# A change to a kernel

A Trainium2 kernel in raw Bass. Each change is traced through the code before it is run; then its result is given, and at the end why.

## The inputs

From the reference program:

~~~python
kernel_name = 'mk_adj_preln_d4_adj_r2_318d94'
~~~

The reference program's inputs, by name, type and shape:

~~~text
x: float32 [2048, 128]
adj: float32 [2048, 2048]
L1_gnn_W: float32 [128, 256]
L1_gnn_b: float32 [128]
L2_gnn_conv_w: float32 [7, 128, 128]
L2_gnn_conv_b: float32 [7, 128]
L2_gnn_pool_w: float32 [3, 128]
L2_gnn_bn_g: float32 [7, 128]
L2_gnn_bn_b: float32 [7, 128]
L3_gnn_weight: float32 [256, 128]
~~~

## The kernel

This version passes the check below. Parts that the changes do not touch are left out, as marked.

~~~python
import concourse.bass as bass
from concourse import mybir
from contextlib import ExitStack
F32 = mybir.dt.float32
F16 = mybir.dt.float16
BF16 = mybir.dt.bfloat16
I32 = mybir.dt.int32
U32 = mybir.dt.uint32
ALU = mybir.AluOpType
ACT = mybir.ActivationFunctionType
AX = mybir.AxisListType
P = 128
N0 = 2048
NL = [N0 >> l for l in range(4)]
TL = [n // P for n in NL]
QL = [max(1, n // 512) for n in NL]
CW = [min(512, n) for n in NL]
# ... lines 18 to 22 left out
GL = [0, 1, 2, 3, 2, 1, 0]
RANKS_BEFORE = {3: 2, 4: 1, 5: 0}
class Banks:
# ... lines 26 to 28 left out
        self.at = {}
        self.turn = {"aux": 0}
    def plan(self, stage, n, banks=None):
        for i in range(n):
            b = banks[i % len(banks)] if banks else 4 + self.turn["aux"] % 4
            if not banks:
                self.turn["aux"] += 1
            self.at[(stage, i)] = (b, self.count[b])
            self.count[b] += 1
    def bank(self, stage, i=0):
        return self.at[(stage, i)][0]
    def wait_free(self, pe, stage, i=0):
        b, nth = self.at[(stage, i)]
        if nth:
            pe.wait_ge(self.free[b], nth)
    def filled(self, ins, stage, i=0):
        ins.then_inc(self.full[self.at[(stage, i)][0]], 1)
    def wait_full(self, eng, stage, i=0):
        b, nth = self.at[(stage, i)]
        eng.wait_ge(self.full[b], nth + 1)
    def read(self, ins, stage, i=0):
        ins.then_inc(self.free[self.at[(stage, i)][0]], 1)
    def wait_read(self, eng, stage, i=0):
        b, nth = self.at[(stage, i)]
        eng.wait_ge(self.free[b], nth + 1)
class Steps:
    def __init__(self, eng, sem):
        self.eng, self.sem, self.n = eng, sem, 0
    def did(self, ins):
        ins.then_inc(self.sem, 1)
        self.n += 1
    def settle(self):
        self.eng.wait_ge(self.sem, self.n)
def graph_stack_kernel(nc, x, adj, sage_w, sage_b, conv_w, conv_b, pool_w, bn_g, bn_b, cat_w, out, debug=None):
    ctx = ExitStack()
    with ctx:
        def sb(name, shape, dt=F32):
            return ctx.enter_context(nc.sbuf_tensor(name, shape, dt))
        sems = {}
        def sem(name):
            if name not in sems:
                sems[name] = ctx.enter_context(nc.semaphore(name))
            return sems[name]
# ... lines 72 to 76 left out
        big = sb("big", [P, 32768])
        mid = sb("mid", [P, 14336])
        def view(base, kb, shape, dt=F32):
            size = 1
            for n in shape:
                size *= n
            words = size * (4 if dt in (F32, I32, U32) else 2) // 4
            a = base[:, int(kb * 256):int(kb * 256) + words]
            if dt != F32:
                a = a.bitcast(dt)
            if len(shape) == 2:
                a = a.rearrange("p (a b) -> p a b", a=shape[0])
            return a
# ... lines 90 to 97 left out
        aT = {1: view(mid, 0, [8, NL[1]]), 2: view(mid, 40, [4, NL[2]]), 3: view(mid, 48, [2, NL[3]])}
# ... lines 99 to 122 left out
        dn_row = {0: view(mid, 40, [N0]), 1: view(mid, 32, [NL[1]]), 2: view(mid, 52, [NL[2]]),
                  3: view(big, 127, [NL[3]])}
        sel_l = [view(big, 32 * j, [16, 1024], F16) for j in range(2)]
        sel_b = [[view(big, 64 + 8 * s + 4 * j, [16, P], F16) for j in range(2)] for s in range(3)]
        g_ring = [view(big, 88 + 8 * s, [N0]) for s in range(3)]
        b_ring = [[view(big, 112 + 8 * s + 4 * j, [N0], F16) for j in range(2)] for s in range(2)]
        gst = [view(big, 96 + 4 * s, [1024]) for s in range(2)]
        bst = [view(big, 104 + 4 * s, [1024]) for s in range(2)]
        nst = [view(big, 88 + 4 * s, [1024]) for s in range(2)]
        zTs = view(big, 112, [1024])
        ys = view(big, 116, [8, P])
        xin = view(big, 120, [1024])
# ... lines 135 to 140 stand in the diff
        xs_s = view(big, 116, [4, P])
        rank_row = {0: view(mid, 50, [N0], F16), 1: view(mid, 48, [NL[1]], F16), 2: view(big, 114, [NL[2]], F16)}
        rank_diag = view(mid, 55, [4, P], F16)
        up_hot = {0: [view(mid, 40 + 4 * s, [N0], F16) for s in range(2)],
                  1: [view(big, 116 + 2 * s, [NL[1]], F16) for s in range(2)],
                  2: [view(big, 116 + 2 * s, [NL[2]], F16) for s in range(2)]}
        feat2 = view(big, 124, [NL[2]])
        feat3 = view(big, 126, [NL[3]])
        def lsel(l):
            return view(big, 64, [TL[l], NL[l + 1]]), view(big, 80, [TL[l], NL[l + 1]])
        ident = sb("ident", [P, P])
        ident16 = sb("ident16", [P, P], F16)
        plus_s = sb("plus_s", [P, P], F16)
        minus_s = sb("minus_s", [P, P], F16)
        ones = sb("ones", [P, P])
# ... lines 156 to 161 stand in the diff
        cols = sb("cols", [P, 24])
        rnorm = sb("rnorm", [P, 6])
        stats = sb("stats", [P, 16, 6])
# ... lines 165 to 175 stand in the diff
        vals = sb("vals", [P, 16])
        rank = [sb(f"rank{l}", [P, TL[l]]) for l in range(3)]
        perm = [sb(f"perm{l}", [P, TL[l] // 2], I32) for l in range(3)]
        permf = sb("permf", [P, 8])
# ... lines 180 to 185 stand in the diff
        bk.plan("msg", 4, accs)
        bk.plan("adjT", 64)
        bk.plan("csum", 1)
# ... lines 189 to 191 left out
        bk.plan("dnrow0", 4)
        bk.plan("out1", 4)
        bk.plan("hT2", 4)
# ... lines 195 to 208 stand in the diff
        for rt in range(4):
            bk.plan(f"selL0_{rt}", 4)
        bk.plan("selB0_0", 4)
        for c in range(8):
# ... lines 213 to 218 left out
            else:
                if c < 7:
                    bk.plan(f"selB0_{c + 1}", 4)
                for half in range(2):
                    bk.plan(f"sel0_{c}_{half}", 1, [2 * (c % 2) + half])
# ... lines 224 to 232 stand in the diff
                for rt in range(TL[l + 1]):
                    bk.plan(f"selL{l}_{rt}", QL[l])
                    bk.plan(f"selB{l}_{rt}", QL[l])
                for c in range(TL[l + 1]):
                    bk.plan(f"sel{l}_{c}", 1, [c % 4])
# ... lines 238 to 248 left out
        levels, down, up, convs = range(4), (1, 2), (2, 1, 0), range(7)
        signals = {
            "ln_mv": [(s, 16) for s in range(4)], "ln_std": [(s, 4) for s in range(4)],
            "ln_r": [(s, 4) for s in range(4)], "ln_h": [(s, 16) for s in range(4)],
            "x_hi": [(s, 4) for s in (1, 3)], "x_lo": [(s, 4) for s in (1, 3)],
            "y_hi": [(g, 16) for g in (0, 6)], "z": [(g, QL[GL[g]]) for g in convs],
            "bn_mv": [(g, 1) for g in convs], "bn_std": [(g, 1) for g in convs],
# ... lines 256 to 267 stand in the diff
            "up_hot_used": [(l, TL[l + 1] - 1) for l in up],
        }
        for r in range(2):
            signals[f"a_out_{r}"] = [(l, 8 * TL[l]) for l in down]
            signals[f"gs_in_{r}"] = signals[f"bs_in_{r}"] = [(l, 8 * TL[l + 1]) for l in down]
        def at(name, stage, n):
            before = 0
            for s, total in signals[name]:
                if s == stage:
                    return sem(name), before + n
                before += total
            raise KeyError((name, stage))
        def aux(stage, i=0):
            return ps[:, bk.bank(stage, i), :]
# ... lines 282 to 287 left out
        def scratch(l):
            if l == 0:
                return srow0, cmp0, pay0, xs0
            return srow_s, cmp_s, pay_s, xs_s
        def blk(t):
            return slice((t % 4) * P, (t % 4 + 1) * P)
        def chunk_tiles(l, q):
            return range(4 * q, min(4 * q + 4, TL[l]))
        def ring_row_in(eng, it):
            eng.wait_ge(sem(f"row_in{it % 4}"), 16 * (it // 4 + 1))
        def sel_read(eng, l, c):
            if l == 1:
                bk.wait_read(eng, f"sel0_{c}_0")
                bk.wait_read(eng, f"sel0_{c}_1")
# ... lines 302 to 308 stand in the diff
            sp.dma_start(x_nat[:, :, :], x.rearrange("(t p) d -> p t d", p=P)).then_inc(sem("x_in"), 16)
            sp.dma_start(vec_rows[0:7, :], conv_b).then_inc(sem("vec_in"), 16)
            sp.dma_start(vec_rows[7:14, :], bn_g).then_inc(sem("vec_in"), 16)
            sp.dma_start(vec_rows[14:21, :], bn_b).then_inc(sem("vec_in"), 16)
            sp.dma_start(vec_rows[21:24, :], pool_w).then_inc(sem("vec_in"), 16)
            sp.dma_start(sagew, sage_w).then_inc(sem("vec_in"), 16)
            for it in range(16):
                if it >= 4:
                    sp.wait_ge(sem("row_used_pe"), it - 3)
                    if it % 2:
                        sp.wait_ge(sem("rows_dve"), (it - 4) // 2 + 1)
                    else:
                        sp.wait_ge(sem("rows_act"), (it - 4) // 2 + 1)
                    sp.wait_ge(sem("colacc"), it - 3)
                sp.dma_start(ring[it % 4], adj[it * P:(it + 1) * P, :]).then_inc(sem(f"row_in{it % 4}"), 16)
                if it == 3:
                    sp.dma_start(cw[:, :, :], conv_w.rearrange("g c o -> c g o")).then_inc(sem("w_in"), 16)
                    sp.dma_start(sageb, sage_b.partition_broadcast(P)).then_inc(sem("bias_in"), 16)
            sp.wait_ge(sem("at_hi"), 64)
            bk.wait_read(sp, "adjT", 60)
            bk.wait_read(sp, "adjT", 61)
            bk.wait_read(sp, "adjT", 62)
            bk.wait_read(sp, "adjT", 63)
            for j in range(2):
                for jt in range(0, 16, 4):
                    sp.dma_start(atp_dram[j][jt * P:(jt + 4) * P, :].rearrange("(t p) k -> p t k", p=P),
                                 atp[j][:, jt:jt + 4, :]).then_inc(sem("at_out"), 16)
            def pay_out(l):
                for q in range(QL[l]):
                    bk.wait_read(sp, f"pay{l}", q)
                sp.dma_start(pay_dram[l].rearrange("(t p) d -> p t d", p=P), scratch(l)[2][:, 0:TL[l], :])\
                    .then_inc(sem("pay_out"), 16)
            def rows_out(l):
                for c in range(TL[l]):
                    sp.wait_ge(*at("unit", l, c + 1))
                    sel_read(sp, l, c)
# ... lines 345 to 351 stand in the diff
                sp.dma_start(at_lo[:, jt:jt + 4, :],
                             atp_dram[1][jt * P:(jt + 4) * P, :].rearrange("(t p) k -> p t k", p=P))\
                    .then_inc(sem("at_lo_back"), 16)
            pay_out(0)
            rows_out(1)
            for half in range(2):
                bk.wait_full(sp, f"sel0_7_{half}")
            for jt in range(0, 16, 4):
                sp.dma_start(at_hi[:, jt:jt + 4, :],
                             atp_dram[0][jt * P:(jt + 4) * P, :].rearrange("(t p) k -> p t k", p=P))\
                    .then_inc(sem("at_hi_back"), 16)
            pay_out(1)
            rows_out(2)
# ... lines 365 to 371 stand in the diff
            at_lo_in(12)
            for q in range(4):
                bk.wait_full(sp, "dnrow0b", q)
            sp.dma_start(catw, cat_w.rearrange("(a c) o -> c a o", a=2)).then_inc(sem("catw_in"), 16)
            for q in range(4):
                bk.wait_read(sp, "out3", q)
                sp.dma_start(out[q * 512:(q + 1) * 512, :].rearrange("(t p) d -> p t d", p=P),
                             x_nat[:, 4 * q:4 * q + 4, :]).then_inc(sem("out"), 16)
            sp.wait_ge(sem("out"), 64)
        @block.gpsimd
        def _(pool):
            for tile in (ident[:, :], ident16[:, :], plus_s[:, :], minus_s[:, :], below):
                nc.gpsimd.memset(tile, 0.0).then_inc(sem("cleared"), 1)
            nc.gpsimd.memset(ones[:, :], 1.0).then_inc(sem("ones"), 1)
            nc.gpsimd.memset(ones_bf[:, :], 1.0).then_inc(sem("ones"), 1)
            nc.gpsimd.memset(ones16[:, :], 1.0).then_inc(sem("ones"), 1)
            pool.wait_ge(sem("cleared"), 5)
            for tile, fill, op in ((ident[:, :], 1.0, ALU.not_equal), (ident16[:, :], 1.0, ALU.not_equal),
                                   (plus_s[:, :], S, ALU.not_equal), (minus_s[:, :], -S, ALU.not_equal),
                                   (below, 1.0, ALU.is_ge)):
                nc.gpsimd.affine_select(out=tile, in_=tile, compare_op=op, fill=fill,
# ... lines 393 to 398 stand in the diff
            pool.wait_ge(sem("consts"), 5)
            for it in range(16):
                ring_row_in(pool, it)
# ... lines 402 to 404 left out
                nc.gpsimd.tensor_tensor(dblk[:, it % 2, :], a[:, it * P:(it + 1) * P], ident[:, :], ALU.add)\
                    .then_inc(sem("dblk"), 1)
                if it:
                    pool.wait_ge(sem("colacc"), it)
                    nc.gpsimd.tensor_tensor(colacc, colacc, a, ALU.add).then_inc(sem("colacc"), 1)
# ... lines 410 to 415 left out
            def gather_features(l):
                pool.wait_ge(*at("pay_out", l, 16))
                for t in range(TL[l + 1]):
                    gather(scratch(l)[3][:, t, :], pay_dram[l], perm[l][:, t:t + 1].bitcast(U32), sem("xs_in"))
            def unit_diag(l, c):
                sel_read(pool, l, c)
                b = aT[l][:, c, c * P:(c + 1) * P]
                nc.gpsimd.affine_select(out=b, in_=b, compare_op=ALU.not_equal, fill=1.0,
                                        base=0, pattern=[[-1, P]], channel_multiplier=1)\
                    .then_inc(sem("unit"), 1)
            pool.wait_ge(*at("bn", 0, 4))
            nc.gpsimd.iota(iota16, pattern=[[1, N0]], base=0, channel_multiplier=0,
                           allow_small_or_imprecise_dtypes=True).then_inc(sem("iota"), 1)
# ... lines 429 to 453 left out
            for l in (1, 2):
                for c in range(TL[l]):
                    sel_read(pool, l, c)
                nc.gpsimd.iota(iota_s, pattern=[[1, 512]], base=0, channel_multiplier=0,
                               allow_small_or_imprecise_dtypes=True).then_inc(sem("iota"), 1)
                bk.wait_read(pool, f"perm{l}")
                pool.wait_ge(*at("aT_out", l, 16 * TL[l]))
                for r in range(2):
                    pool.wait_ge(*at(f"a_out_{r}", l, 16 * TL[l] // 2))
                for rt in range(TL[l + 1]):
                    if rt >= 2:
                        for q in range(QL[l]):
                            bk.wait_full(pool, f"selL{l}_{rt - 2}", q)
                            bk.wait_full(pool, f"selB{l}_{rt - 2}", q)
                    pl = perm[l][:, rt:rt + 1].bitcast(U32)
                    gather(gst[rt % 2][:, 0:NL[l]], a_dram[l], pl, sem(f"gs_in_{rt % 2}"))
                    gather(bst[rt % 2][:, 0:NL[l]], at_dram[l], pl, sem(f"bs_in_{rt % 2}"))
# ... lines 471 to 474 left out
        def _(act):
            def copy_out(stage, i, dst, src, **kw):
                bk.wait_full(act, stage, i)
                bk.read(nc.scalar.activation(dst, src, ACT.Copy, **kw), stage, i)
            def layernorm(s, split):
# ... lines 480 to 484 left out
                def rest(c):
# ... lines 486 to 490 left out
                    if split:
                        act.wait_ge(*at("ln_h", s, 4 * c + 4))
                        nc.scalar.activation(xh[:, 4 * c:4 * c + 4, :], h_nat[:, 4 * c:4 * c + 4, :],
                                             ACT.Copy, scale=S).then_inc(sem("x_hi"), 1)
# ... lines 495 to 500 left out
            nc.scalar.activation(sagewT, aux("setup")[:, 0:256], ACT.Copy).then_inc(sem("sagewT"), 1)
# ... lines 502 to 506 left out
            for it in range(16):
                for q in range(4):
                    bk.wait_full(act, "adjT", 4 * it + q)
                    nc.scalar.activation(at_hi[:, 4 * q:4 * q + 4, it * P:(it + 1) * P],
                                         aux("adjT", 4 * it + q).rearrange("p (a b) -> p a b", a=4),
                                         ACT.Copy, scale=S).then_inc(sem("at_hi"), 1)
# ... lines 513 to 521 left out
            for q in range(4):
                copy_out("msg", q, zT0[:, q * 512:(q + 1) * 512], ps[:, q, :])
            def hT_out(stage):
                for q in range(4):
                    copy_out(stage, q, hT[:, q * 512:(q + 1) * 512], aux(stage, q))
            def product_out(stage):
                for q in range(4):
                    copy_out(stage, q, zT0[:, q * 512:(q + 1) * 512], ps[:, q, :], scale=1.0 / (S * S))
            def degree_root(l):
                act.wait_ge(*at("deg", l, 2))
                nc.scalar.activation(degs[:, 1, 0:TL[l]], degs[:, 0, 0:TL[l]], ACT.Sqrt)\
                    .then_inc(sem("deg_root"), 1)
            def dn_row_out(l, stage):
# ... lines 535 to 542 stand in the diff
                for q in range(QL[l]):
                    bk.wait_full(act, f"y{g}", q)
                    ts = chunk_tiles(l, q)
                    for t in ts:
                        src = aux(f"y{g}", q)[:, blk(t)]
                        if l == 0:
                            nc.scalar.activation(xh[:, t, :], src, ACT.Copy, scale=dny[:, t:t + 1])\
                                .then_inc(sem("y_hi"), 1)
                        else:
# ... lines 552 to 557 stand in the diff
                        copy_out(f"rankrow{up}", q, rank_row[up][:, q * CW[up]:(q + 1) * CW[up]],
                                 aux(f"rankrow{up}", q)[:, 0:CW[up]])
                for q in range(QL[l]):
                    bk.wait_read(act, f"conv{g}", q)
# ... lines 562 to 568 left out
                for q in range(QL[l]):
                    sl = slice(q * w, (q + 1) * w)
                    nc.scalar.activation(bn_out(g)[:, sl], z_of(g)[:, sl], ACT.Identity,
                                         bias=bnp[:, 5:6], scale=bnp[:, 4:5]).then_inc(sem("bn"), 1)
            def pooling(l):
                bk.wait_read(act, f"scol{l}")
                nc.scalar.activation(vals[:, 0:TL[l]], scol[:, 0:TL[l]], ACT.Tanh).then_inc(sem("vals"), 1)
                act.wait_ge(*at("vals", l, 1))
                pay = scratch(l)[2]
                for q in range(QL[l]):
                    bk.wait_full(act, f"pay{l}", q)
                    ts = chunk_tiles(l, q)
                    for t in ts:
                        ins = nc.scalar.activation(pay[:, t, 0:P], aux(f"pay{l}", q)[:, blk(t)],
# ... lines 583 to 603 stand in the diff
            dn_row_out(0, "dnrow0")
            product_out("prod1")
            layernorm(2, False)
            hT_out("hT2")
            conv(0)
            pooling(0)
            def sel_l0(rt):
                for q in range(4):
                    bk.wait_full(act, f"selL0_{rt}", q)
                    nc.scalar.activation(sel_l[0][:, 4 * q:4 * q + 4, rt * P:(rt + 1) * P],
                                         aux(f"selL0_{rt}", q).rearrange("p (a b) -> p a b", a=4), ACT.Copy, scale=S)\
                        .then_inc(sem("sel_hi"), 1)
            def sel_b0(c):
                if c >= 3:
                    for half in range(2):
                        bk.wait_full(act, f"sel0_{c - 3}_{half}")
# ... lines 620 to 641 left out
            def up_natural(l):
                for q in range(QL[l + 1]):
                    n = len(chunk_tiles(l + 1, q))
                    bk.wait_full(act, f"upnat{l}", q)
                    nc.scalar.activation(up_parts[0][:, 4 * q:4 * q + n, :].rearrange("p a b -> p (a b)"),
# ... lines 647 to 655 stand in the diff
                    for rt in range(TL[l + 1]):
                        for q in range(QL[l]):
                            n = len(chunk_tiles(l, q))
                            copy_out(f"selL{l}_{rt}", q, lsel(l)[0][:, 4 * q:4 * q + n, rt * P:(rt + 1) * P],
                                     aux(f"selL{l}_{rt}", q)[:, 0:n * P].rearrange("p (a b) -> p a b", a=n))
                    for c in range(TL[l + 1]):
                        copy_out(f"sel{l}_{c}", 0, aT[l + 1][:, c, :], ps[:, c % 4, 0:NL[l + 1]])
                    kept_features(l)
            for g, l in ((3, 2), (4, 1), (5, 0)):
                up_natural(l)
                if l == 0:
                    dn_row_out(0, "dnrow0b")
# ... lines 668 to 672 left out
        def _(dve):
            own = Steps(dve, sem("dve_own"))
# ... lines 675 to 710 left out
            V.tensor_tensor(degs[:, 0, 0:3], cols[:, 21:24], cols[:, 21:24], ALU.mult).then_inc(sem("pool_sq"), 1)
# ... lines 712 to 735 left out
            def add_message(q):
                bk.wait_full(dve, "msg_nat", q)
                for t in range(4 * q, 4 * q + 4):
                    ins = V.scalar_tensor_tensor(x_nat[:, t, :], aux("msg_nat", q)[:, blk(t)], csum[:, 0, t:t + 1],
                                                 x_nat[:, t, :], ALU.mult, ALU.add)
                bk.read(ins, "msg_nat", q)
                bk.wait_read(dve, "msg_nat", q)
            layernorm(1, add_message, True)
            def degrees(l):
                n = TL[l]
                if l == 0:
                    dve.wait_ge(sem("rows_act"), 8)
# ... lines 748 to 761 stand in the diff
                V.tensor_scalar(degs[:, 0, 0:n], degs[:, 0, 0:n], 1e-30, None, ALU.max).then_inc(sem("deg"), 1)
                dve.wait_ge(*at("deg_root", l, 1))
                own.did(V.reciprocal(degs[:, 1, 0:n], degs[:, 1, 0:n]))
                own.settle()
                V.tensor_tensor(dn[l][:, :], degs[:, 1, 0:n], degs[:, 2, 0:n], ALU.mult).then_inc(sem("dn"), 1)
# ... lines 767 to 789 left out
            def conv(g, stage_dn):
                l, w = GL[g], CW[GL[g]]
                if l == 0:
                    for q in range(4):
                        dve.wait_ge(*at("y_hi", g, 4 * q + 4))
                        dve.wait_ge(sem("dny"), 1)
                        for t in chunk_tiles(0, q):
                            ins = V.scalar_tensor_tensor(xl[:, t, :], aux(f"y{g}", q)[:, blk(t)], dny[:, t:t + 1],
# ... lines 798 to 807 left out
                def scaled(q):
                    bk.wait_read(dve, stage_dn, q)
                    bk.wait_full(dve, f"conv{g}", q)
                    sl = slice(q * w, (q + 1) * w)
# ... lines 812 to 831 left out
            def pooling(l):
                n, w = NL[l], CW[l]
                srow, cmp = scratch(l)[0:2]
                V.tensor_scalar(pool_b, ones[:, :], cols[:, 21 + l:22 + l], None, ALU.mult).then_inc(sem("pool_b"), 1)
                for q in range(QL[l]):
                    bk.wait_full(dve, f"score{l}", q)
                    bk.read(V.tensor_scalar(srow[:, q * w:(q + 1) * w], ps[:, q, 0:w], rnorm[:, l:l + 1], CLAMP,
                                            ALU.mult, ALU.min), f"score{l}", q)
                for q in range(QL[l]):
                    bk.wait_read(dve, f"score{l}", q)
                V.tensor_scalar(srow[:, 0:n], srow[:, 0:n], -CLAMP, None, ALU.max).then_inc(sem("srow"), 1)
# ... lines 843 to 858 stand in the diff
                    own.settle()
# ... lines 860 to 867 stand in the diff
                k = NL[l + 1]
                for t in range(TL[l]):
                    if t >= 2:
                        dve.wait_ge(*at("hot_used", l, t - 1))
                    V.tensor_scalar(hot[t % 2][:, 0:k], iota[:, 0:k], rank[l][:, t:t + 1], None, ALU.is_equal)\
                        .then_inc(sem("hot"), 1)
                bk.wait_full(dve, f"perm{l}")
                if l == 0:
                    own.did(V.tensor_copy(permf[:, :], aux("perm0")[:, 0:8]))
                bk.read(V.tensor_copy(perm[l][:, :], aux(f"perm{l}")[:, 0:TL[l + 1]]), f"perm{l}")
            conv(0, "dnrow0")
# ... lines 879 to 890 left out
            def sel_b0(c):
                if c >= 3:
                    for half in range(2):
                        bk.wait_full(dve, f"sel0_{c - 3}_{half}")
                for q in range(2):
                    bk.wait_full(dve, f"selB0_{c}", 2 + q)
                    bk.read(V.tensor_copy(sel_b[c % 3][1][:, 8 * q:8 * q + 8, :].rearrange("p a b -> p (a b)"),
                                          aux(f"selB0_{c}", 2 + q).bitcast(F16)), f"selB0_{c}", 2 + q)
            own.settle()
# ... lines 900 to 904 left out
            sel_b0(0)
            sel_l0(4)
            for rt in range(5, 8):
# ... lines 908 to 915 stand in the diff
                conv(l, f"dnrow{l}")
                if l < 3:
                    pooling(l)
                    for rt in range(TL[l + 1]):
                        for q in range(QL[l]):
                            n = len(chunk_tiles(l, q))
                            bk.wait_full(dve, f"selB{l}_{rt}", q)
# ... lines 923 to 928 stand in the diff
                hot = up_hot[l]
                for r in range(TL[l + 1]):
                    if r >= 2:
                        dve.wait_ge(*at("up_hot_used", l, r - 1))
                    V.tensor_scalar(hot[r % 2], rank_row[l], index_col[:, r:r + 1], None, ALU.is_equal)\
                        .then_inc(sem("up_hot"), 1)
                    if r == min(1, TL[l + 1] - 1):
                        for q in range(QL[l + 1]):
                            n = len(chunk_tiles(l + 1, q))
                            hi, lo = [part[:, 4 * q:4 * q + n, :].rearrange("p a b -> p (a b)") for part in up_parts]
                            dve.wait_ge(*at("up_hi", l, q + 1))
                            bk.read(V.scalar_tensor_tensor(lo, aux(f"upnat{l}", q)[:, 0:n * P], SY, hi,
                                                           ALU.mult, ALU.subtract), f"upnat{l}", q)
                for q in range(QL[l]):
                    bk.wait_full(dve, f"upin{l}", q)
                    sl = slice(q * CW[l], (q + 1) * CW[l])
# ... lines 945 to 960 left out
        def _(pe):
            T = nc.tensor
            def transposes(stage, q, src, n):
                bk.wait_free(pe, stage, q)
                for i in range(n):
                    ins = T.transpose(aux(stage, q)[:, i * P:(i + 1) * P], src(i), ident[:, :])
                bk.filled(ins, stage, q)
            pe.wait_ge(sem("consts"), 5)
            pe.wait_ge(sem("ones"), 3)
# ... lines 970 to 1013 left out
            def product(stage, ready, correction, passes, hooks={}):
# ... lines 1015 to 1024 left out
                for s, (wait, pairs) in enumerate(passes):
                    wait()
                    last = s == len(passes) - 1
# ... lines 1028 to 1060 left out
            def dense_out(s, w1, w2):
                for q in range(4):
# ... lines 1063 to 1065 left out
                    for t in range(4 * q, 4 * q + 4):
                        o, c = aux(f"out{s}", q)[:, blk(t)], slice(t * P, (t + 1) * P)
                        T.matmul(o, hT[:, c], w1, start=True, stop=False)
                        ins = T.matmul(o, zT0[:, c], w2, start=False, stop=True)
                    bk.filled(ins, f"out{s}", q)
            def repeat_dn(l, stage):
                for q in range(QL[l]):
                    pe.wait_ge(*at("dn_blocks", stage, chunk_tiles(l, q)[-1] + 1))
                    bk.wait_free(pe, stage, q)
                    bk.filled(T.matmul(aux(stage, q)[:, 0:CW[l]], ones[:, :],
                                       diag[:, 0:len(chunk_tiles(l, q)), :].rearrange("p a b -> p (a b)"),
                                       start=True, stop=True), stage, q)
            pe.wait_ge(sem("sagewT"), 1)
            repeat_dn(0, "dnrow0")
# ... lines 1080 to 1085 stand in the diff
                    ready(q)
                    bk.wait_free(pe, f"y{g}", q)
                    for t in chunk_tiles(l, q):
# ... lines 1089 to 1094 stand in the diff
                        ts = chunk_tiles(up, q)
                        pe.wait_ge(*at("rank_diag", up, ts[-1] + 1))
                        bk.wait_free(pe, f"rankrow{up}", q)
                        bk.filled(T.matmul(aux(f"rankrow{up}", q)[:, 0:CW[up]], ones16[:, :],
                                           rank_diag[:, 0:len(ts), :].rearrange("p a b -> p (a b)"),
                                           start=True, stop=True), f"rankrow{up}", q)
                if l == 0:
                    product(f"conv{g}", lambda c: bk.wait_read(pe, f"y{g}", c), plus_s,
                            passes or [(lambda: None, both)])
                    return
                for q in range(QL[l]):
                    bk.wait_free(pe, f"conv{g}", q)
                for q in range(QL[l]):
                    bk.wait_read(pe, f"y{g}", q)
                for q in range(QL[l]):
                    for k in range(TL[l]):
                        last = k == TL[l] - 1
                        if last:
                            for kk in chunk_tiles(l, q):
                                T.matmul(ps[:, q, blk(kk)], ys[:, kk, :], ident[:, :], start=False, stop=False,
# ... lines 1115 to 1121 stand in the diff
                pe.wait_ge(*at("pool_b", l, 1))
                for q in range(QL[l]):
                    pe.wait_ge(*at("bn", l, q + 1))
                    bk.wait_free(pe, f"score{l}", q)
                    bk.filled(T.matmul(ps[:, q, 0:w], pool_b, res[l][:, q * w:(q + 1) * w], start=True, stop=True),
                              f"score{l}", q)
                pe.wait_ge(*at("srow", l, 1))
                bk.wait_free(pe, f"scol{l}")
                for t in range(TL[l]):
                    ins = T.transpose(aux(f"scol{l}")[:, t:t + 1], srow[0:1, t * P:(t + 1) * P], ident[0:1, 0:1])
                bk.filled(ins, f"scol{l}")
                to_natural(f"pay{l}", lambda q: None, res[l], l)
# ... lines 1134 to 1148 stand in the diff
                    for u in range(TL[l + 1]):
                        ins = T.matmul(aux(f"perm{l}")[:, u:u + 1], hot[t % 2][:, u * P:(u + 1) * P],
                                       index16[:, t:t + 1], start=(t == 0 and u == 0),
# ... lines 1152 to 1154 left out
                bk.filled(ins, f"perm{l}")
            def features_transposed(l):
                pe.wait_ge(*at("xs_in", l, 16 * TL[l + 1]))
                for q in range(QL[l + 1]):
                    transposes(f"xs{l}", q, lambda i: scratch(l)[3][:, 4 * q + i, :], len(chunk_tiles(l + 1, q)))
            conv(0, lambda q: bk.wait_read(pe, "hT2", q))
# ... lines 1161 to 1175 left out
            def sel_product(c, halves):
                for q in range(4):
                    bk.wait_read(pe, f"selB0_{c}", q)
                for half in halves:
                    bk.wait_free(pe, f"sel0_{c}_{half}")
# ... lines 1181 to 1206 left out
            for c in range(1, 8):
                if c < 7:
                    sel_b0(c + 1)
                sel_product(c, [0, 1])
# ... lines 1211 to 1224 stand in the diff
                pooling(l)
                rsel, csel = lsel(l)
                for rt in range(TL[l + 1]):
                    pe.wait_ge(*at(f"gs_in_{rt % 2}", l, 16 * (rt // 2 + 1)))
                    for q in range(QL[l]):
                        transposes(f"selL{l}_{rt}", q, lambda i: gst[rt % 2][:, (4 * q + i) * P:(4 * q + i + 1) * P],
                                   len(chunk_tiles(l, q)))
                    pe.wait_ge(*at(f"bs_in_{rt % 2}", l, 16 * (rt // 2 + 1)))
                    for q in range(QL[l]):
                        transposes(f"selB{l}_{rt}", q, lambda i: bst[rt % 2][:, (4 * q + i) * P:(4 * q + i + 1) * P],
                                   len(chunk_tiles(l, q)))
                for rt in range(TL[l + 1]):
                    for q in range(QL[l]):
                        bk.wait_read(pe, f"selL{l}_{rt}", q)
                        bk.wait_read(pe, f"selB{l}_{rt}", q)
                for c in range(TL[l + 1]):
                    bk.wait_free(pe, f"sel{l}_{c}")
# ... lines 1242 to 1246 left out
            for g, l in ((3, 2), (4, 1), (5, 0)):
# ... lines 1248 to 1264 left out
                if l == 0:
                    repeat_dn(0, "dnrow0b")
                    conv(6, lambda q: bk.wait_read(pe, "upin0", q),
                         [(lambda: pe.wait_ge(sem("at_hi_back"), 64), both[:2]),
                          (lambda: pe.wait_ge(sem("at_lo_back"), 64), both[2:])])
                else:
                    conv(g + 1, lambda q: bk.wait_read(pe, f"upin{l}", q))
# ... lines 1272 to 1293 left out
~~~

## The check

Each version is built for the chip and then run in the instruction-level simulator with its race detector on. The run must end, and the outputs must be finite and agree with the reference within bounds. A version can fail by a data race, a semaphore race, a deadlock, NaN or inf, wrong values, a read of memory that it has not written, or a refusal by the build. The simulator fills memory that was never written with NaN and refuses most reads of bytes that still belong to an earlier tile. The race detector takes semaphore waits and drains, with what follows from them, as order. Queue order serves between TensorE's matmuls and transposes, except in the row-tile case below; on another engine it does not order a compute instruction's write after an earlier compute instruction's read, whatever the distance. It also counts as data races, when nothing orders them, two engines on one PSUM bank and 32-partition quadrant, reads included; two matmuls from different row tiles of one tiling mode into one bank and quadrant; and two Pool instructions in which different Q7 cores both read or both write the same 16 partitions, the cores being counted from each operand's start partition. A wait on an engine's compute instruction covers its earlier compute instructions. Most reads of SBUF or PSUM bytes last written under another tensor's name are refused, padding included.

## Change 1, to the kernel above

~~~diff
--- before.py
+++ after.py
@@ -135,6 +135,7 @@
         up_parts = [view(big, 124 + 2 * j, [8, P], F16) for j in range(2)]
         srow_s = view(big, 64, [1024])
         cmp_s = [view(big, 68 + 2 * s, [1024], BF16) for s in range(2)]
+        passed_junk = {0: view(mid, 24, [N0], BF16), 1: view(big, 72, [1024], BF16), 2: view(big, 72, [1024], BF16)}
         hot_s = [view(big, 68 + 2 * s, [512], F16) for s in range(2)]
         iota_s = view(big, 76, [512], F16)
         pay_s = view(big, 120, [8, P])
@@ -156,6 +157,8 @@
         ones_bf = sb("ones_bf", [P, 1], BF16)
         ones16 = sb("ones16", [P, P], F16)
         index16 = sb("index16", [P, 16], F16)
+        later = sb("later", [P, 16])
+        passed = sb("passed", [P, 16])
         eps = sb("eps", [P, 2])
         index_col = sb("index_col", [P, 16])
         cw = sb("cw", [P, 7, P])
@@ -165,11 +168,11 @@
         mv = sb("mv", [P, 16, 2])
         lnp = sb("lnp", [P, 3, 16])
         rows = sb("rows", [P, 16])
+        asum = {1: view(mid, 36, [NL[1]]), 2: view(mid, 50, [NL[2]])}
         csum = sb("csum", [P, 3, 16])
         dn = [sb(f"dn{l}", [P, TL[l]]) for l in range(4)]
         dny = sb("dny", [P, 16])
         degs = sb("degs", [P, 3, 16])
-        rsum = {l: sb(f"rsum{l}", [P, TL[l], 2]) for l in (1, 2, 3)}
         bnst = sb("bnst", [P, 4, 6])
         bnp = sb("bnp", [P, 8])
         scol = sb("scol", [P, 16])
@@ -180,6 +183,10 @@
         full = [sem(f"bank{b}_full") for b in range(8)]
         free = [sem(f"bank{b}_free") for b in range(8)]
         bk = Banks(full, free)
+        def nat_in_conv(l, n):
+            return [(n // 4, n // 2 % 2)] if l == 1 and n % 2 else []
+        def nat_in_pooling(l, t):
+            return {0: [], 1: [(4 + t // 2, t % 2)], 2: [(t, 0)]}[l]
         accs = [0, 1, 2, 3]
         bk.plan("setup", 1)
         bk.plan("pnorm", 1)
@@ -195,14 +202,23 @@
         def plan_gcn(g):
             q = QL[GL[g]]
             bk.plan(f"y{g}", q)
+            if g in (1, 2, 3):
+                bk.plan(f"rowsum{g}", 1)
+                bk.plan(f"dnrow{g}", q)
             if g in RANKS_BEFORE:
                 bk.plan(f"rankrow{RANKS_BEFORE[g]}", QL[RANKS_BEFORE[g]])
             bk.plan(f"conv{g}", q, accs)
+            for n in range(q * TL[GL[g]]):
+                for rt, i in nat_in_conv(g, n):
+                    bk.plan(f"nat{g}_{rt}_{i}", 1)
         def plan_pool(l):
             bk.plan(f"score{l}", QL[l], accs)
             bk.plan(f"scol{l}", 1)
             bk.plan(f"pay{l}", QL[l])
             bk.plan(f"rank{l}", 1)
+            for t in range(TL[l]):
+                for rt, i in nat_in_pooling(l, t):
+                    bk.plan(f"nat{l}_{rt}_{i}", 1)
             bk.plan(f"perm{l}", 1)
         plan_gcn(0)
         plan_pool(0)
@@ -224,9 +240,6 @@
                 if c == 2:
                     bk.plan("xs0", 2)
         for l in (1, 2, 3):
-            for rt in range(TL[l]):
-                bk.plan(f"nat{l}_{rt}", QL[l])
-            bk.plan(f"dnrow{l}", QL[l])
             plan_gcn(l)
             if l < 3:
                 plan_pool(l)
@@ -256,12 +269,13 @@
             "bn_par": [(g, 1) for g in convs], "bn": [(g, QL[GL[g]]) for g in convs],
             "vals": [(l, 1) for l in levels], "rank_diag": [(l, TL[l]) for l in up],
             "srow": [(l, 1) for l in levels], "pool_b": [(l, 1) for l in levels],
-            "cmp": [(l, 3 * TL[l] - 2) for l in levels], "cmp_used": [(l, TL[l] - 1) for l in levels],
+            "cmp": [(l, 2 * TL[l] - 1) for l in levels], "passed": [(l, TL[l] - 1) for l in range(3)],
+ "cmp_used": [(l, TL[l] - 1) for l in levels],
             "deg": [(l, 2) for l in levels],
             "deg_root": [(l, 1) for l in levels], "dn": [(l, 1) for l in levels],
             "dn_blocks": [("dnrow0", 16), ("dnrow1", 8), ("dnrow2", 4), ("dnrow3", 2), ("dnrow0b", 16)],
             "unit": [(l, TL[l]) for l in (1, 2, 3)], "pay_out": [(l, 16) for l in levels],
-            "iota": [(l, 1) for l in levels], "hot": [(l, TL[l]) for l in range(3)],
+            "iota": [(l, 1) for l in levels], "hot": [(l, TL[l]) for l in range(3)], "asum": [(l, TL[l] - 2) for l in down],
             "hot_used": [(l, TL[l] - 1) for l in range(3)],
             "xs_in": [(l, 16 * TL[l + 1]) for l in range(3)], "aT_out": [(l, 16 * TL[l]) for l in down],
             "up_hi": [(l, QL[l + 1]) for l in up], "up_hot": [(l, TL[l + 1]) for l in up],
@@ -302,7 +316,7 @@
             else:
                 bk.wait_read(eng, f"sel{l - 1}_{c}")
         def cmps(l, t):
-            return 3 * (t + 1) - 1 - (1 if t == TL[l] - 1 else 0)
+            return 2 * (t + 1) - (1 if t == TL[l] - 1 else 0)
         block = ctx.enter_context(nc.Block())
         @block.sync
         def _(sp):
@@ -345,7 +359,7 @@
                     sp.dma_start(at_dram[l][c * P:(c + 1) * P, :], aT[l][:, c, :]).then_inc(sem("aT_out"), 16)
                 for rt in range(TL[l]):
                     for q in range(QL[l]):
-                        bk.wait_read(sp, f"nat{l}_{rt}", q)
+                        bk.wait_read(sp, f"nat{l}_{rt}_{q}")
                     sp.dma_start(a_dram[l][rt * P:(rt + 1) * P, :], nst[rt % 2][:, 0:NL[l]])\
                         .then_inc(sem(f"a_out_{rt % 2}"), 16)
             def at_lo_in(jt):
@@ -365,7 +379,6 @@
             pay_out(2)
             for c in range(TL[3]):
                 bk.wait_full(sp, f"sel2_{c}")
-                bk.wait_read(sp, f"nat3_{c}")
             for jt in range(0, 12, 4):
                 at_lo_in(jt)
             bk.wait_full(sp, "upin0", 3)
@@ -393,6 +406,8 @@
                                         base=0, pattern=[[-1, P]], channel_multiplier=1)\
                     .then_inc(sem("consts"), 1)
             nc.gpsimd.iota(index_col[:, :], pattern=[[P, 16]], base=0, channel_multiplier=1,
+                           allow_small_or_imprecise_dtypes=True).then_inc(sem("index_col"), 1)
+            nc.gpsimd.iota(later[:, :], pattern=[[-P, 16]], base=15 * P, channel_multiplier=0,
                            allow_small_or_imprecise_dtypes=True).then_inc(sem("index_col"), 1)
             nc.gpsimd.iota(index16[:, :], pattern=[[P, 16]], base=0, channel_multiplier=1,
                            allow_small_or_imprecise_dtypes=True).then_inc(sem("index_col"), 1)
@@ -535,8 +550,15 @@
                 for q in range(QL[l]):
                     copy_out(stage, q, dn_row[l][:, q * CW[l]:(q + 1) * CW[l]], aux(stage, q)[:, 0:CW[l]],
                              scale=1.0 / (S * SY) if l == 0 else 1.0)
+            def natural(l, rt, q):
+                if rt >= 2 and q == 0:
+                    act.wait_ge(*at(f"a_out_{rt % 2}", l, 16 * (rt // 2)))
+                copy_out(f"nat{l}_{rt}_{q}", 0, nst[rt % 2][:, q * CW[l]:(q + 1) * CW[l]],
+                         aux(f"nat{l}_{rt}_{q}")[:, 0:CW[l]])
             def conv(g):
                 l, w = GL[g], CW[GL[g]]
+                if g in (1, 2, 3):
+                    degree_root(l)
                 act.wait_ge(*at("dn", l, 1))
                 if l == 0:
                     act.wait_ge(sem("dny"), 1)
@@ -552,6 +574,11 @@
                             ins = nc.scalar.activation(ys[:, t, :], src, ACT.Copy, scale=dn[l][:, t:t + 1])
                             if t == ts[-1]:
                                 bk.read(ins, f"y{g}", q)
+                if g in (1, 2, 3):
+                    dn_row_out(l, f"dnrow{l}")
+                for n in range(QL[l] * TL[l]):
+                    for rt, q in nat_in_conv(g, n):
+                        natural(l, rt, q)
                 if g in RANKS_BEFORE:
                     up = RANKS_BEFORE[g]
                     for q in range(QL[up]):
@@ -583,21 +610,22 @@
                                                    ACT.Copy, scale=vals[:, t:t + 1])
                         if t == ts[-1]:
                             bk.read(ins, f"pay{l}", q)
+                cmp = scratch(l)[1]
+                for t in range(TL[l]):
+                    if t < TL[l] - 1:
+                        b = (t + 1) * P
+                        act.wait_ge(*at("cmp", l, cmps(l, t)))
+                        if t:
+                            act.wait_ge(*at("passed", l, t))
+                        nc.scalar.activation(passed_junk[l][:, 0:NL[l] - b], cmp[t % 2][:, b:NL[l]], ACT.Copy,
+                                             accum_out=passed[:, t:t + 1]).then_inc(sem("passed"), 1)
+                    for rt, q in nat_in_pooling(l, t):
+                        natural(l, rt, q)
             def kept_features(l):
                 dst = {0: feat1, 1: feat2, 2: feat3}[l]
                 for q in range(QL[l + 1]):
                     w = CW[l + 1]
                     copy_out(f"xs{l}", q, dst[:, q * w:(q + 1) * w], aux(f"xs{l}", q)[:, 0:w])
-            def natural_rows(l):
-                for rt in range(TL[l]):
-                    if rt >= 2 and l < 3:
-                        act.wait_ge(*at(f"a_out_{rt % 2}", l, 16 * (rt // 2)))
-                    w = CW[l]
-                    for q in range(QL[l]):
-                        bk.wait_full(act, f"nat{l}_{rt}", q)
-                        bk.read(nc.scalar.activation(nst[rt % 2][:, q * w:(q + 1) * w],
-                                                     aux(f"nat{l}_{rt}", q)[:, 0:w], ACT.Copy,
-                                                     accum_out=rsum[l][:, rt, q:q + 1]), f"nat{l}_{rt}", q)
             layernorm(1, True)
             degree_root(0)
             hT_out("hT1")
@@ -647,9 +675,6 @@
                                          aux(f"upnat{l}", q)[:, 0:n * P], ACT.Copy, scale=SY)\
                         .then_inc(sem("up_hi"), 1)
             for l in (1, 2, 3):
-                natural_rows(l)
-                degree_root(l)
-                dn_row_out(l, f"dnrow{l}")
                 conv(l)
                 if l < 3:
                     pooling(l)
@@ -748,14 +773,10 @@
                     dve.wait_ge(sem("rows_dve"), 8)
                     own.did(V.tensor_scalar(degs[:, 0, :], rows[:, :], 2.0, None, ALU.add))
                 else:
-                    for rt in range(n):
-                        for q in range(QL[l]):
-                            bk.wait_read(dve, f"nat{l}_{rt}", q)
-                    if QL[l] == 2:
-                        own.did(V.scalar_tensor_tensor(degs[:, 0, 0:n], rsum[l][:, :, 0], 1.0, rsum[l][:, :, 1],
-                                                       ALU.add, ALU.add))
-                    else:
-                        own.did(V.tensor_scalar(degs[:, 0, 0:n], rsum[l][:, :, 0], 1.0, None, ALU.add))
+                    bk.wait_full(dve, f"rowsum{l}")
+                    bk.read(V.tensor_scalar(degs[:, 0, 0:n], aux(f"rowsum{l}")[:, 0:n], 1.0, None, ALU.add),
+                            f"rowsum{l}")
+                    bk.wait_read(dve, f"rowsum{l}")
                 own.settle()
                 V.tensor_scalar(degs[:, 2, 0:n], degs[:, 0, 0:n], 0.0, None, ALU.is_gt).then_inc(sem("deg"), 1)
                 dve.wait_ge(*at("deg", l, 1))
@@ -843,16 +864,14 @@
                 bk.wait_full(dve, f"scol{l}")
                 bk.read(V.tensor_copy(scol[:, 0:TL[l]], aux(f"scol{l}")[:, 0:TL[l]]), f"scol{l}")
                 bk.wait_read(dve, f"scol{l}")
-                dve.wait_ge(sem("index_col"), 2)
+                dve.wait_ge(sem("index_col"), 3)
                 for t in range(TL[l]):
                     m, a, b = cmp[t % 2], t * P, (t + 1) * P
                     if t >= 2:
                         dve.wait_ge(*at("cmp_used", l, t - 1))
+                        dve.wait_ge(*at("passed", l, t - 1))
                     own.did(V.scalar_tensor_tensor(ties, srow[:, a:b], scol[:, t:t + 1], below,
                                                    ALU.is_equal, ALU.mult))
-                    if a:
-                        V.tensor_scalar(m[:, 0:a], srow[:, 0:a], scol[:, t:t + 1], None, ALU.is_lt)\
-                            .then_inc(sem("cmp"), 1)
                     if b < n:
                         V.tensor_scalar(m[:, b:n], srow[:, b:n], scol[:, t:t + 1], None, ALU.is_le)\
                             .then_inc(sem("cmp"), 1)
@@ -860,8 +879,14 @@
                     V.scalar_tensor_tensor(m[:, a:b], srow[:, a:b], scol[:, t:t + 1], ties, ALU.is_lt, ALU.add)\
                         .then_inc(sem("cmp"), 1)
                     dve.wait_ge(*at("cmp", l, cmps(l, t)))
+                last = TL[l] - 1
+                dve.wait_ge(*at("passed", l, last))
+                own.did(V.tensor_tensor(passed[:, 0:last], later[:, 16 - TL[l]:15], passed[:, 0:last], ALU.subtract))
+                own.did(V.memset(passed[:, last:last + 1], 0.0))
+                own.settle()
                 bk.wait_full(dve, f"rank{l}")
-                bk.read(V.tensor_copy(rank[l][:, :], aux(f"rank{l}")[:, 0:TL[l]]), f"rank{l}")
+                bk.read(V.tensor_tensor(rank[l][:, :], aux(f"rank{l}")[:, 0:TL[l]], passed[:, 0:TL[l]], ALU.add),
+                        f"rank{l}")
                 bk.wait_read(dve, f"rank{l}")
                 dve.wait_ge(*at("iota", l, 1))
                 iota, hot = (iota16, hot0) if l == 0 else (iota_s, hot_s)
@@ -908,8 +933,20 @@
                 sel_l0(rt)
                 sel_l0_low(rt - 1)
             sel_l0_low(7)
+            def add_rows(l, c):
+                dve.wait_ge(*at("unit", l, c + 1))
+                dve.wait_ge(*at("unit", l, c))
+                if c == 1:
+                    ins = V.tensor_tensor(asum[l], aT[l][:, 0, :], aT[l][:, 1, :], ALU.add)
+                else:
+                    dve.wait_ge(*at("asum", l, c - 1))
+                    ins = V.tensor_tensor(asum[l], asum[l], aT[l][:, c, :], ALU.add)
+                ins.then_inc(sem("asum"), 1)
             for c in range(1, 8):
                 sel_b0(c)
+                if c >= 3:
+                    add_rows(1, c - 2)
+            add_rows(1, 6)
             for l in (1, 2, 3):
                 degrees(l)
                 dn_blocks(l, f"dnrow{l}")
@@ -923,6 +960,8 @@
                             bk.read(V.tensor_copy(lsel(l)[1][:, 4 * q:4 * q + n, rt * P:(rt + 1) * P],
                                                   aux(f"selB{l}_{rt}", q)[:, 0:n * P]
                                                   .rearrange("p (a b) -> p a b", a=n)), f"selB{l}_{rt}", q)
+                    for c in range(1, TL[l + 1] - 1):
+                        add_rows(l + 1, c)
             for g, l in ((3, 2), (4, 1), (5, 0)):
                 for q in range(QL[l]):
                     bk.wait_read(dve, f"rankrow{l}", q)
@@ -1080,6 +1119,23 @@
             dense_out(1, sagewT[:, 0:128], sagewT[:, 128:256])
             pe.wait_ge(sem("w_in"), 16)
             h_transposed(2)
+            def natural(l, rt, q):
+                transposes(f"nat{l}_{rt}_{q}", 0, lambda i: aT[l][:, 4 * q + i, rt * P:(rt + 1) * P],
+                           len(chunk_tiles(l, q)))
+            def row_sums(l):
+                for c in range(TL[l]):
+                    pe.wait_ge(*at("unit", l, c + 1))
+                    sel_read(pe, l, c)
+                if l < 3:
+                    pe.wait_ge(*at("asum", l, TL[l] - 2))
+                first = asum[l] if l < 3 else aT[l][:, 0, :]
+                bk.wait_free(pe, f"rowsum{l}")
+                for t in range(TL[l]):
+                    sl = slice(t * P, (t + 1) * P)
+                    o = aux(f"rowsum{l}")[:, t:t + 1]
+                    T.matmul(o, first[:, sl], ones[:, 0:1], start=True, stop=False)
+                    ins = T.matmul(o, aT[l][:, TL[l] - 1, sl], ones[:, 0:1], start=False, stop=True)
+                bk.filled(ins, f"rowsum{l}")
             def conv(g, ready, passes=None):
                 l, w = GL[g], CW[GL[g]]
                 for q in range(QL[l]):
@@ -1089,6 +1145,9 @@
                         ins = T.matmul(aux(f"y{g}", q)[:, blk(t)], xin_of(g)[:, t * P:(t + 1) * P], cw[:, g, :],
                                        start=True, stop=True)
                     bk.filled(ins, f"y{g}", q)
+                if g in (1, 2, 3):
+                    row_sums(l)
+                    repeat_dn(l, f"dnrow{l}")
                 if g in RANKS_BEFORE:
                     up = RANKS_BEFORE[g]
                     for q in range(QL[up]):
@@ -1115,7 +1174,10 @@
                                          skip_group_check=True)
                         ins = T.matmul(ps[:, q, 0:w], ys[:, k, :], aT[l][:, k, q * w:(q + 1) * w],
                                        start=(k == 0), stop=last, skip_group_check=True)
-                    bk.filled(ins, f"conv{g}", q)
+                        if last:
+                            bk.filled(ins, f"conv{g}", q)
+                        for rt, i in nat_in_conv(g, q * TL[l] + k):
+                            natural(l, rt, i)
             def pooling(l):
                 srow, cmp = scratch(l)[0:2]
                 w = CW[l]
@@ -1134,15 +1196,18 @@
                 bk.wait_free(pe, f"rank{l}")
                 for t in range(TL[l]):
                     pe.wait_ge(*at("cmp", l, cmps(l, t)))
-                    for u in range(TL[l]):
+                    for u in range(t, TL[l]):
                         ins = T.matmul(aux(f"rank{l}")[:, u:u + 1], cmp[t % 2][:, u * P:(u + 1) * P], ones_bf[:, :],
                                        start=(t == 0 and u == 0), stop=(t == TL[l] - 1 and u == TL[l] - 1),
                                        skip_group_check=True)
                     if t < TL[l] - 1:
                         ins.then_inc(sem("cmp_used"), 1)
-                bk.filled(ins, f"rank{l}")
+                    else:
+                        bk.filled(ins, f"rank{l}")
+                    for rt, q in nat_in_pooling(l, t):
+                        natural(l, rt, q)
                 hot = hot0 if l == 0 else hot_s
-                pe.wait_ge(sem("index_col"), 2)
+                pe.wait_ge(sem("index_col"), 3)
                 bk.wait_free(pe, f"perm{l}")
                 for t in range(TL[l]):
                     pe.wait_ge(*at("hot", l, t + 1))
@@ -1211,14 +1276,6 @@
                 if c == 2:
                     features_transposed(0)
             for l in (1, 2, 3):
-                for c in range(TL[l]):
-                    pe.wait_ge(*at("unit", l, c + 1))
-                    sel_read(pe, l, c)
-                for rt in range(TL[l]):
-                    for q in range(QL[l]):
-                        transposes(f"nat{l}_{rt}", q, lambda i: aT[l][:, 4 * q + i, rt * P:(rt + 1) * P],
-                                   len(chunk_tiles(l, q)))
-                repeat_dn(l, f"dnrow{l}")
                 conv(l, lambda q: bk.wait_read(pe, f"xs{l - 1}", q))
                 if l == 3:
                     break
~~~

### Trace

1. The hunks in order.
 - `passed_junk` views: level 0 at mid 24 KiB (4 KiB bf16), levels 1 and 2 at big 72 KiB (2 KiB).
 - `later`, `passed` [P,16]; `asum` at mid 36 (4 KiB) and mid 50 (2 KiB); `rsum` removed.
 - Bank plans: `rowsum`, `dnrow` after `y`; `nat{l}_{rt}_{i}` one tile each, inside conv and pooling.
 - Signals: `cmp` 2·TL−1, `passed` TL−1, `asum` TL−2.
 - SP: waits renamed; the `nat3` wait goes.
 - Pool: a third `index_col` iota. ACT: `natural`, degree root in conv, `accum_out` into `passed`.
 - DVE: degrees from PSUM, rank correction, `add_rows`. PE: `row_sums`, `natural`, rank matmuls for u ≥ t.

2. Rank arithmetic. Before, block u < t of `cmp[t]` held `is_lt`, counting j in tile t with score above i's. Block u > t holds `is_le`: srow_i ≤ scol_j. Now for j in tile t, `passed[:,t]` sums over i in later tiles of (s_i ≤ s_j). The rank of j receives the number of later i with s_i > s_j, which is laterCount − passed. `later[:, c]` = 15P − cP. The slice `16-TL:15` at TL=16 gives 15P−tP for t=0, or 1920, and there are 2048−128=1920 later elements. At TL=8, column 8 gives 7·128=896, correct. At TL=4, column 12 gives 384, correct. The last column is set to 0. The formula holds exactly; counts up to 1920 are summed in fp32.

3. Rank matmul flags. At t=0 all u from 0 run, with start only at u=0, which clears the bits of the bank for all quadrants. The rest overwrite, then accumulate. Column u receives t=0..u. For the last t, u is only TL−1, with stop. Columns 0..TL−2 get no stop flag, but `skip_group_check` is set, and earlier only the last column had one too. The Trainium skill's PSUM page says `last_mm` acts as 0x0, so this closes.

4. `cmp` counts. Each t < last gives 2 increments, the last gives 1: total 2·TL−1. `cmps(l,t)` = 2(t+1), minus 1 at the end, so 15 at TL=8. It matches. DVE waits on `cmps(l,t)` each trip, so its own order is kept.

5. `cmp` reuse. DVE at t ≥ 2 waits `cmp_used` t−1 and `passed` t−1, covering tile t−2 on both readers. ACT at t waits `passed` ≥ t before rewriting the junk, which orders its own WAW. After pooling, `hot_s` shares big 68..72 with `cmp_s`: DVE waits `passed` last before hot, and `rank` full covers PE's reads. The last cmp tile is read by PE only. Junk at big 72..74 does not meet `iota_s` at 76. `lsel` at 64..96 is written later by ACT itself at 64..80: rsel at level 1 is [8,512] fp32, 16 KiB, containing the junk. ACT's junk write before `lsel(0)` copies is ordered through DVE's `passed` wait, then hot, perm, gathers, PE, bank full. Was a reader of big 72 alive at pooling(1)? `sel_b` (64..88) is read by PE in `sel_product`, and conv 1 full follows on PE's queue; closed. For pooling(2), `lsel(1)` readers are PE's sel1 products, earlier on PE's queue than scores; closed.

6. Level 0 junk at mid 24..28. `aT[1]` occupies mid 0..32 but is first written after sel products, later. Which level 0 scratch lies there is in left-out lines (`srow0, cmp0, pay0, xs0`). The printed rows do not show a clash: `rank_row[0]` is at 50, `dn_row[0]` at 40..48. `aT[1]` is written by `sel0` outputs after perm, ordered after `passed`. What pooling(0) keeps in mid 24..28 stands in unprinted lines and cannot be decided.

7. `asum[1]` at mid 36..40. Nearby: `aT[1]` 0..32, `dn_row[1]` 32..36, `aT[2]` 40..48, `rank_row[1]` 48..50, `asum[2]` 50..52, `dn_row[2]` 52..54. All are disjoint. `asum[1]` is written during the c loop from c=3, after pooling(0). `rank_row[0]` at 50..54 and `rank_diag` at 55 are used in the up path, after row sums of level 2. Scratch at 36..40 may be level 0's, which is unprinted; its use ends with `xs0`, planned at c=2. At c=3, DVE has passed `bk.wait_full(sel0_0_half)`, which PE issued before `features_transposed(0)`. If `xs0` were at 36 the PE transposes after c=2's product might race, but its address is left out.

8. `add_rows(l,c)` waits `unit` c+1. For c=1 it reads tiles 0 and 1. Unit count c+1=2 covers Pool's `unit_diag` 0 and 1. Do the waits cover the writers of the rest of the tile? Pool does `sel_read(pool,l,c)` before each unit, so transitive order covers the ACT or DVE copies. `at("unit", l, c)` is weaker and harmless. The count for l=1: c−2 for c=3..7 gives 1..5, then 6: six increments, equal to TL−2=6. For l=2: `range(1, 3)` gives 1,2: TL−2=2. For l=3, `range(1, 1)` is empty. At l=0 nothing. `asum` omits tile TL−1, which the second matmul adds; c=6 is included. Values match.

9. Could `add_rows` deadlock in the c loop? `add_rows(1,1)` after `sel_b0(3)` needs tiles 0 and 1 read from sel0_0, sel0_1. PE orders `sel_b0(c+1)` then `sel_product(c)`; sel_product(1) needs selB0_1 read by DVE, done. DVE after `sel_b0(7)` does add_rows 5, needing tile 5, whose product needs selB0_5; done. `add_rows(1,6)` needs selB0_6; done. Who evacuates sel0 halves is unprinted; if DVE did, it would be inside the loop, and the printed DVE loop has only `sel_b0`. Closed. For `add_rows(2,c)` the sel1 outputs come from ACT after all selL, fine, and Pool's units follow.

10. Row sums on PE. `aT[3]` path: first is tile 0, last is tile 1; two tiles. `o` is one column with start=True on each column of a bank: the group completes before the next starts, and cleared bits keep data. Correct. fp32 operands throughout. Degrees: sum over k of aT[k,i] is the row sum of A; formerly `accum_out` of nat rows. Equal.

11. Bank order. The plan in conv is y, rowsum, dnrow, rankrow, conv, nat. PE follows y, row_sums, repeat_dn, rankrow, conv, nat. For l=1, n odd, n in 0..15: (n//4, n//2%2): n=1→(0,0), 3→(0,1), 5→(1,0)… 15→(3,1). PE's `q*TL+k` has the same range. Pooling l=1: t=0→(4,0), 7→(7,1): 8 more, total 16. Level 2: 4 tiles. In `plan_gcn`, `nat_in_conv(g, n)` with g=1 is GL 1; g=5 has level 1 but g is passed, so empty. ACT and PE pass g also. Level 0 pooling is empty.

12. Deadlock order. ACT in conv: `degree_root`, then wait `dn`, then y copies, dnrow, nat, rankrow. DVE's degrees need `rowsum` full, which PE issues after y; y(l) takes at most two aux banks plus one. PE's y waits free banks used four aux plans earlier, all evacuated without these. `dnrow` at l=1 takes 2: y0,y1,rowsum,dn0 fill four banks, dn1 needs y0's bank freed by ACT after `dn`, which needs only rowsum. Closed. For g=3, nat is empty and rankrow follows dnrow on ACT. The l=1 nat copies in conv precede ACT's wait for the `conv` evacuation, which is only on DVE. `natural` for rt=2 waits `a_out_0` 16; SP's rows_out(1) writes rt=0 after nat1_0_0 and _1, having waited `unit` for all and `pay_out(0)`. It closes.

13. SP order matters next: rows_out(1) completes all rt, including rt 4..7 from pooling(1), before `bk.wait_full(sp,"sel0_7_…")` and the loads back into `at_hi`, then `pay_out(1)`. Does pooling(1) need pay1? ACT writes pay then `passed`, then nat; its rt=6 wait for `a_out_0` 48 needs SP storing rt=4, which needs nat1_4_1 copied. Fine. Pool gathers need perm, and nothing earlier needs pay_out. Closed. `nst` at big 88..96 is disjoint from `gst` at 96. `nst` against `lsel` csel at 80..96: level 1 csel is [8,512] fp32, 80..96, overlapping `nst`. DVE writes csel after selB full, from gathers which wait `a_out_r` 64 each, so SP reads are done. At level 2, ACT's `nst` writes occur in pooling(2), after PE's sel1 products read csel; ACT copied sel1 outputs, so ordered.

14. SP at level 3: the removed `nat3` wait guarded `at_lo_in`. `at_lo`'s address is unprinted; `nst` writes for level 3 are gone too, and `sel2` full covers the products' reads.

15. `passed` tile on DVE: WAR across levels. ACT at pooling(1) writes `passed[:,0]` after `cmp`, which DVE issued after its `bk.wait_read(rank0)`; ordered. The memset of the last column and the subtract settle before use. DVE writes at 1 after ACT's level 0: ordered by `passed` waits. `later` is read after `index_col` ≥ 3, covering all three iotas in count. The up path reads `index_col` tile after these.

16. bf16 junk with fp32 accumulator: the skill's activation table page says the accumulator adds fp32 results along the free dim, so the junk dtype does not round the count. DVE `degs` write after older readers: `degs[:,0]` for l=1 is read by ACT `deg_root(0)`, long complete and waited by DVE.

17. Weighing: counts, bank turns and values agree. The riskiest new access is ACT's level 0 junk at mid 24..28, whose later reuse closes through `dve.wait_ge(*at("passed", l, last))`, while its earlier tenants are unprinted. The forecast is a pass.

Verdict before the run: it passes the check (chance of passing: 73 in 100).

### Result

The version deadlocked.

~~~text
DeadlockException: Deadlock detected!
simulate(): machine quiescent with 41 timeline(s) still parked — deadlock:
  core 0 I-1228: parked on SemWait { wait: SyncWait { sync_type: semaphore, id: 104, ant_name: Some("bank4_full"), wait_mode: sem_ge_imm, wait_value: Some(47), wait_reg: None }, receive_overhead_ns: 8 }
  core 0 I-179: parked on SemWait { wait: SyncWait { sync_type: semaphore, id: 112, ant_name: Some("bank4_free"), wait_mode: sem_ge_imm, wait_value: Some(47), wait_reg: None }, receive_overhead_ns: 0 }
  core 0 I-2350: parked on SemWait { wait: SyncWait { sync_type: semaphore, id: 184, ant_name: Some("cmp_used"), wait_mode: sem_ge_imm, wait_value: Some(20), wait_reg: None }, receive_overhead_ns: 11 }
  core 0 I-516: parked on SemWait { wait: SyncWait { sync_type: semaphore, id: 113, ant_name: Some("bank5_free"), wait_mode: sem_ge_imm, wait_value: Some(48), wait_reg: None }, receive_overhead_ns: 8 }
  core 0 I-5965: parked on SemWait { wait: SyncWait { sync_type: semaphore, id: 112, ant_name: Some("bank4_free"), wait_mode: sem_ge_imm, wait_value: Some(46), wait_reg: None }, receive_overhead_ns: 29 }
[cut]
~~~

## Trying a fix

In the printed part of the message a wait for `cmp_used` 20 is parked: 15 from level 0 plus 5, so DVE is at t = 6 of `pooling(1)`. PE has given 19, for t = 0 to 3. `plan_pool` takes `rank1` and then eight `nat1` tiles from four rotating banks, so the fourth, `nat1_5_1`, returns to the bank of `rank1`. After t = 3 its `wait_free` (`bank4_free` 46) needs DVE's read of `rank1`, which needs PE's t = 7. The waits for `bank4_full` 47 and `bank4_free` 47 are that tile's copy and store. The line at fault is `bk.plan(f"nat{l}_{rt}_{i}", 1)`. These tiles must rotate over the other three auxiliary banks while `rank` accumulates. Planning them so keeps the interleaving, and covers level 2 too.

~~~diff
--- before.py
+++ after.py
@@ -219,5 +219,5 @@
             for t in range(TL[l]):
                 for rt, i in nat_in_pooling(l, t):
-                    bk.plan(f"nat{l}_{rt}_{i}", 1)
+                    bk.plan(f"nat{l}_{rt}_{i}", 1, [4 + (bk.bank(f"rank{l}") - 3 + t % 3) % 4])
             bk.plan(f"perm{l}", 1)
         plan_gcn(0)
~~~

Each `nat` tile now waits only for `scol`, `pay` or a `nat` tile three trips earlier, all read without `rank`. Eight and four turns less leave the rotation unchanged modulo 4, so `perm` and later stages keep their banks, and plan order still follows PE order. The risk is a second fault behind the deadlock, in the later levels or in unprinted tenants of the new views; the printed orders there close, so a pass is likelier. Chance of passing: 82 in 100.

The patched version passed the check.

The run confirms the cause at level 1: the patch cures the deadlock (the patched version was not run on a chip). "must rotate over the other three" is too strong: two banks of `accs` that level 1's `score` leaves unused would serve too (not run). "waits only for `scol`, `pay`" fails at level 2, whose first `nat` follows `dnrow2`, which is also read without `rank`. Level 2 did not need the cure: its fourth `nat` tile comes after `filled`. Given up: one bank of slack for `nat` copies.

## Why change 1 failed

A bank that is open for accumulation may not come round again before its `filled`, since its `wait_free` then waits on a read that needs that `filled`. The rule is in the code: `Banks.plan` turns through four banks and `wait_free` counts reads. Before the change the rank loop took no aux bank besides that of `rank`; the `nat` tiles came ahead of `conv`. The Trainium skill's page on hangs names unsatisfiable semaphore waits as a cause, so a chip would hang too (not run).

The trace in hindsight. Step 12 ran the bank turn by hand for conv only, and no step ran it for pooling. Step 11 had counted "Pooling l=1: t=0→(4,0), 7→(7,1): 8 more" but compared plan order only, not which banks were still open.

It was assumed that matching order makes the turn safe. In the printed code seven of the eight `nat` tiles (t=0 to 6) lie between `wait_free` and the `filled` that stands in the `else` of `if t < TL[l] - 1`; the patched version keeps that interleaving and changes only the banks.

Step 13 is also false where it says that `rows_out(1)` completes all rt: SP stops at rt=5, q=1. Step 17's "bank turns and values agree" rests on the missing count. Step 5 names `lsel(0)` where the view that covers the level 1 junk is `lsel(1)`.

To carry over. When evacuated tiles are interleaved into a loop that keeps one rotating PSUM bank open, count the turns taken between that bank's `wait_free` and its `filled`. If they reach the number of rotating banks before `filled`, the issuing engine waits on its own unfinished work.
